# A change to a kernel

A Trainium2 kernel in raw Bass. Each change is traced through the code before it is run; then its result is given, and at the end why.

## The inputs

From the reference program:

~~~python
kernel_name = 'mk_decoder_preln_d2_seqx_r8_54b733'
~~~

The reference program's inputs, by name, type and shape:

~~~text
x: float32 [64, 64, 128]
ctx_1024: float32 [64, 64, 128]
mask_1x1xSxS2_bk0: bool [1, 1, 64, 64]
L0_attn_w_dw: float32 [128, 3]
L0_attn_w_pw: float32 [128, 128]
L0_attn_w_qkv: float32 [384, 128]
L0_attn_w_o: float32 [128, 128]
L0_attn_w_gate: float32 [128, 128]
L0_attn_b_gate: float32 [128]
L0_attn_ln_g: float32 [128]
L0_attn_ln_b: float32 [128]
L0_attn_w_moe_gate: float32 [4, 128]
L0_attn_w1: float32 [4, 512, 128]
L0_attn_b1: float32 [4, 512]
L0_attn_w2: float32 [4, 128, 512]
L0_attn_b2: float32 [4, 128]
L0_xattn_g1: float32 [128]
L0_xattn_b1: float32 [128]
L0_xattn_g2: float32 [128]
L0_xattn_b2: float32 [128]
L0_xattn_Wq: float32 [128, 1024]
L0_xattn_Wkv: float32 [128, 2048]
L0_xattn_Wout: float32 [1024, 128]
L0_ffn_router_w: float32 [8, 128]
L0_ffn_rg: float32 [8, 128, 512]
L0_ffn_ru: float32 [8, 128, 512]
L0_ffn_rd: float32 [8, 512, 128]
L0_ffn_sg: float32 [128, 1024]
L0_ffn_su: float32 [128, 1024]
L0_ffn_sd: float32 [1024, 128]
L1_attn_Wq: float32 [128, 128]
L1_attn_bq: float32 [128]
L1_attn_Wk: float32 [128, 128]
L1_attn_bk: float32 [128]
L1_attn_Wv: float32 [128, 128]
L1_attn_bv: float32 [128]
L1_attn_Wo: float32 [128, 128]
L1_attn_bo: float32 [128]
L1_xattn_Wq: float32 [128, 1024]
L1_xattn_Wk: float32 [128, 1024]
L1_xattn_Wv: float32 [128, 1024]
L1_xattn_Wo: float32 [1024, 128]
L1_xattn_rel_bias: float32 [16, 32]
L1_ffn_router_w: float32 [8, 128]
L1_ffn_router_b: float32 [8]
L1_ffn_expert_w: float32 [8, 128, 128]
L1_ffn_expert_b: float32 [8, 128]
~~~

## The kernel

This version passes the check below. Parts that the changes do not touch are left out, as marked.

~~~python
from contextlib import ExitStack
import concourse.bass as bass
from concourse import mybir
import numpy as np
F32 = mybir.dt.float32
U32 = mybir.dt.uint32
U8 = mybir.dt.uint8
ALU = mybir.AluOpType
ACT = mybir.ActivationFunctionType
AX = mybir.AxisListType
P = 128
D = 128
SEQ = 64
NSEQ = 64
TOKENS = NSEQ * SEQ
TILES = TOKENS // P
GT = 4
GROUPS = TILES // GT
GB = GT * P // SEQ
N = GT * P
H = 16
HP = H // 2
DH0 = D // H
DHX = 64
# ... lines 25 to 30 left out
CAP = max(int(1.25 * TOKENS / E1), 1)
# ... lines 32 to 38 left out
def stage_semaphore(nc, m, name):
    m.stage_semaphores.append(nc.alloc_semaphore(name=name))
    return m.stage_semaphores[-1]
# ... lines 42 to 45 left out
def over(ap, axis, count):
    shape = list(ap.shape)
    return ap.unsqueeze(axis).broadcast_to(shape[:axis] + [count] + shape[axis:])
def tiles_of(ap):
    return ap.rearrange("p (t n) -> p t n", n=P)
def seqs_of(ap):
    return ap.rearrange("p (b t) -> p b t", t=SEQ)
class Shared:
    pass
class NormSemaphores:
    def __init__(self, sem, name):
        self.sums = sem(name + "_sums")
        self.stats = sem(name + "_stats")
        self.var = sem(name + "_var")
        self.rstd = sem(name + "_rstd")
        self.normed = sem(name + "_normed")
def step_of(g, d):
    return g, d
def count(step, per, extra):
    g, d = step
    return per * g + (per * d + extra)
def reach(engine, sem, value):
    if not isinstance(value, int) or value > 0:
        engine.wait_ge(sem, value)
# ... lines 70 to 81 left out
def later(step, n):
    return step_of(step[0], step[1] + n)
def norm_stats(dve, m, step, src, sem, count_of_norms, before, tiles=2):
    total = tiles * count_of_norms
    for t in range(tiles):
        dve.bn_stats(m.bn[:, t, :], src(t)).then_inc(sem.sums, 1)
    dve.wait_ge(sem.sums, count(step, total, tiles * (before + 1)))
    dve.memset(m.spare[:], 0.0)
    for t in range(tiles):
        dve.bn_aggr(m.mean_var[:, t, :], m.bn[:, t, :]).then_inc(sem.stats, 1)
    dve.wait_ge(sem.stats, count(step, total, tiles * (before + 1)))
    dve.tensor_scalar(m.var_eps[:, 0:tiles], m.mean_var[:, 0:tiles, 1], LN_EPS, None, ALU.add).then_inc(sem.var, 1)
def norm_root(pool, m, step, sem, count_of_norms, before, tiles=2):
    pool.wait_ge(sem.var, count(step, count_of_norms, before + 1))
    pool.tensor_tensor(m.rstd[:, 0:tiles], m.var_eps[:, 0:tiles], m.minus_half[:, 0:tiles], ALU.pow).then_inc(sem.rstd, 1)
def norm_apply(dve, m, step, src, dst, sem, count_of_norms, before, tiles=2):
    dve.wait_ge(sem.rstd, count(step, count_of_norms, before + 1))
# ... lines 99 to 105 stand in the diff
    HIDS = E0 * F0
    OUTS = E0 * GT
    HL = HP // 2
    HALF = P // 2
    ROUNDS = GB // 2
    with ExitStack() as ctx:
        def sb(name, shape):
            return ctx.enter_context(nc.sbuf_tensor("la_" + name, shape, F32))
        def sem(name):
# ... lines 115 to 123 stand in the diff
        low = sb("low", [P, 2, N])
        phi = sb("phi", [P, 2, N])
        k_prefix = sb("k_prefix", [P, N])
        qk = sb("qk", [P, N])
# ... lines 128 to 144 left out
        FIRST, SECOND, THIRD, FOURTH = (m.bank(n) for n in range(4))
# ... lines 146 to 148 left out
        ln = NormSemaphores(sem, "ln")
        ln2 = NormSemaphores(sem, "ln2")
# ... lines 151 to 197 left out
        b2_added = sem("b2_added")
# ... lines 199 to 205 left out
        with nc.Block() as block:
            @block.sync
            def _(sp):
# ... lines 209 to 216 stand in the diff
                sp.dma_start(w["rel_bias"][:], dram["rel_bias"]).then_inc(m.loaded_biased, 16)
                sp.wait_ge(m.zeros_ready, 1)
# ... lines 219 to 222 left out
            def _(pe):
                pe.wait_ge(m.loaded_linear, 16)
                pe.wait_ge(m.ready_constants, m.ready_constants_all)
                def hidden(e, n):
# ... lines 227 to 232 stand in the diff
                def output(e, n, tiles):
                    if e is None:
# ... lines 235 to 268 left out
                def numerators(a, rd):
# ... lines 270 to 274 left out
                    for b in range(2):
                        at = SEQ * (2 * rd + b)
                        for up in range(2):
                            for j in range(J):
                                hp = 2 * j + up
# ... lines 280 to 285 stand in the diff
                        reach(pe, h2_ready, count(a, 1, 0))
                        for t in range(GT):
                            mm = pe.transpose(FIRST[:, P * t:P * t + P], xn[:, t, :], w["ident"][:])
# ... lines 289 to 291 left out
                    if a is not None:
                        pe.wait_ge(conv_part, count(a, 3, 3))
                        pe.matmul(SECOND, w["pw"][:], conv[:], start=True, stop=True).then_inc(pw_done, 1)
                    hidden(e, 4)
                    if a is not None:
                        pe.wait_ge(x1_ready, count(a, 1, 1))
                        for n, out in enumerate((FIRST, SECOND, THIRD, FOURTH)):
                            mm = pe.matmul(out, w["qk"][:, n, :], x1T[:], start=True, stop=True)
                        mm.then_inc(qk_done, 1)
                    for n in range(5, 8):
# ... lines 302 to 307 stand in the diff
                        for b in range(GB):
                            for par in range(2):
                                mm = pe.matmul(FIRST[SEQ * par:SEQ * par + SEQ, HP * DH0 * b:HP * DH0 * (b + 1)],
                                               x1T[:, SEQ * b:SEQ * b + SEQ], w["v0"][:, par, :], start=True, stop=True)
# ... lines 312 to 330 left out
                    if a is not None:
                        pe.wait_ge(delta_ready, count(a, 1, 1))
                        pe.wait_ge(den_ready, count(a, 1, 1))
                        pe.matmul(SECOND, w["gate"][:], delta[:], start=True, stop=True).then_inc(gate_done, 1)
                    numerators(a, 3)
                    hidden(e, 15)
# ... lines 337 to 350 stand in the diff
                        pe.wait_ge(ln2.normed, count(a, GT, GT))
                        for t in range(GT):
                            mm = pe.transpose(FIRST[:, P * t:P * t + P], xn2[:, t, :], w["ident"][:])
# ... lines 354 to 363 left out
            def _(act):
# ... lines 365 to 368 left out
                def activate(e, which):
                    if e is None:
                        return
                    for n in which:
# ... lines 373 to 375 left out
                        if n % F0 == 0:
# ... lines 377 to 382 stand in the diff
                        act.activation(hT[:], FIRST, ACT.Copy).then_inc(hT_ready, 1)
                    activate(e, range(8))
                    if e is not None:
                        act.wait_ge(gw_step, count(e, 5, 2))
                        act.activation(gw[:], gw[:], ACT.Exp).then_inc(gw_exp, 1)
# ... lines 388 to 393 stand in the diff
                        for par in range(2):
                            part = slice(SEQ * par, SEQ * par + SEQ)
                            src = FIRST[part].rearrange("p (b j u c) -> p b j u c", b=GB, u=2, c=DH0)
                            for up in range(2):
                                at = DH0 * (2 * up + par)
                                out = vheads[part].rearrange("p b (j u) f -> p b j u f", u=2)[:, :, :, up, at:at + DH0]
                                act.activation(out, src[:, :, :, up, :], ACT.Copy).then_inc(v_ready, 1)
                        act.wait_ge(phi_ready, count(a, 1, 1))
                        for par in range(2):
                            act.activation(kpar[:, :, par, :], seqs_of(phi[:, 1, :]), ACT.Copy,
                                           scale=w["parity"][:, par:par + 1]).then_inc(kpar_ready, 1)
                    activate(e, range(9, 16))
                    if a is not None:
                        act.wait_ge(gate_done, count(a, 1, 1))
                        act.activation(gate[:], SECOND, ACT.Tanh, bias=half_gate[:, 0:1], scale=0.5).then_inc(gate_ready, 1)
                        act.wait_ge(x2_turned, count(a, 1, 1))
                        act.activation(x2[:], tiles_of(FOURTH), ACT.Copy).then_inc(x2_ready, 1)
# ... lines 411 to 416 stand in the diff
                            .then_inc(h2_ready, 1)
                run_groups(act, body)
            @block.gpsimd
            def _(pool):
                pool.memset(vheads[:], 0.0).then_inc(zeroed, 1)
                pool.memset(delta[:], 0.0).then_inc(zeroed, 1)
                pool.wait_ge(m.ready_constants, m.ready_constants_all)
                pool.wait_ge(zeroed, 2)
# ... lines 425 to 430 stand in the diff
                    pool.tensor_tensor(seqs_of(delta[:])[:, :, 1:], x1[:, :, 1:], x1[:, :, :SEQ - 1],
                                       ALU.subtract).then_inc(delta_ready, 1)
                    if nxt is not None:
                        norm_root(pool, m, nxt, ln, 1, 0, GT)
# ... lines 435 to 447 left out
            def _(dve):
                dve.wait_ge(m.loaded_x, 16)
                def row(step):
                    return lambda t: m.X[:, bass.ds(count(step, GT, t), 1), :]
# ... lines 452 to 461 left out
                def body(a, e, nxt):
                    if a is not None:
                        dve.wait_ge(hT_ready, count(a, 1, 1))
                        h, y = seqs_of(hT[:]), seqs_of(conv[:])
                        dve.tensor_scalar(conv[:], hT[:], w["dw"][:, 2:3], None, ALU.mult).then_inc(conv_part, 1)
# ... lines 467 to 486 left out
                        if nxt is not None:
                            dve.wait_ge(hT_turned, count(a, 1, 1))
                            norm_apply(dve, m, nxt, row(nxt), lambda t: xn[:, t, :], ln, 1, 0, GT)
# ... lines 490 to 495 stand in the diff
                        dve.wait_ge(gw_step, count(e, 5, 3))
# ... lines 497 to 499 left out
                        dve.wait_ge(gw_step, count(e, 5, 5))
# ... lines 501 to 506 stand in the diff
                        dve.tensor_tensor_scan(k_prefix[:], w["not_first"][:], phi[:, 1, :], 0.0,
# ... lines 508 to 528 left out
                        dve.tensor_tensor(attnT[:], FIRST, rden[:], ALU.mult).then_inc(attn_ready, 1)
# ... lines 530 to 542 left out
                    if e is not None:
# ... lines 544 to 546 left out
                        dve.tensor_tensor(rows, tiles_of(THIRD), rows, ALU.add).then_inc(b2_added, 1)
                    if a is not None:
                        dve.wait_ge(logits_done, count(a, 1, 1))
                        lg = SECOND[:, 0:GT * E0].rearrange("p (t e) -> p t e", e=E0)
                        dve.tensor_reduce(top[:], lg, AX.X, ALU.max).then_inc(gw_step, 1)
# ... lines 552 to 555 left out
                norm_stats(dve, m, step_of(0, 0), row(step_of(0, 0)), ln, 1, 0, GT)
                norm_apply(dve, m, step_of(0, 0), row(step_of(0, 0)), lambda t: xn[:, t, :], ln, 1, 0, GT)
                dve.wait_ge(m.loaded_linear, 16)
                dve.wait_ge(m.ready_constants, m.ready_constants_all)
# ... lines 560 to 566 stand in the diff
    NS = 2 * P
    KEYS = 2 * SEQ
# ... lines 569 to 575 stand in the diff
    with ExitStack() as ctx:
        def sb(name, shape):
# ... lines 578 to 591 stand in the diff
        probsT = sb("probsT", [P, 2, UP * P])
        top = sb("top", [P, 4, UP])
        total = sb("total", [P, 4, UP])
# ... lines 595 to 608 stand in the diff
        q_ready = sem("q_ready")
        scores_done = sem("scores_done")
# ... lines 611 to 627 left out
        def exists(step):
            return not isinstance(step[0], int) or step[0] + step[1] >= 0
# ... lines 630 to 649 stand in the diff
                    for n, src in enumerate((cn, lat)):
                        for t in range(2):
                            mm = pe.transpose(bank(IN_BANK)[:, NS * n + P * t:NS * n + P * t + P], src[:, t, :],
                                              w["ident"][:])
                    mm.then_inc(kv_turned, 1)
                def turn_back(step, k):
                    pe.wait_ge(kvT_ready, count(step, 2, 2))
# ... lines 657 to 659 left out
                def projection(step, k, n):
                    if n == 0:
                        pe.wait_ge(kvT_ready, count(step, 2, 2))
# ... lines 663 to 696 left out
                def turn_share(share):
                    pe.wait_ge(lns.normed, count(share, 2, 2))
# ... lines 699 to 701 left out
                def body(step, k, ahead):
                    share = later(step, -LAG)
                    for s in range(UNITS if ahead >= 0 else 4):
# ... lines 705 to 722 left out
                            turn_back(later(step, 1), 1 - k)
                        if s == 7 and ahead >= 2:
# ... lines 725 to 750 stand in the diff
                def copy(step, k, n):
                    act.wait_ge(proj_done, count(step, PROJ, n + 1))
                    act.activation(qT[:, k, :, 2 * n:2 * n + 2, :].rearrange("p s a q -> p a s q"),
                                   bank(PROJ_BANK + n % 2).rearrange("p (a s q) -> p a s q", a=2, q=SEQ), ACT.Copy)\
                        .then_inc(q_ready, 1)
                def share_rows(share):
                    act.wait_ge(share_turned, count(share, 1, 1))
                    act.wait_ge(share_kept, count(share, 2, 2))
                    act.activation(shareT[:], tiles_of(bank(OUT_BANK)[:, NS:]), ACT.Copy).then_inc(shareT_ready, 1)
                def body(step, k, ahead):
                    share = later(step, -LAG)
                    for s in range(UNITS if ahead >= 0 else 4):
# ... lines 763 to 765 left out
                        if here and s >= 2 or before and s < 2:
# ... lines 767 to 769 left out
                            act.activation(probsT[:, u % 2], bank(TURN_BANK), ACT.Copy).then_inc(probsT_ready, 1)
# ... lines 771 to 774 left out
                        if here and s >= 3 or before and s < 3:
# ... lines 776 to 781 left out
                            act.activation(attnT[:, t, HP * half:HP * half + HP, SEQ * b:SEQ * b + SEQ],
                                           seqs_of(bank(ATTN_BANK)), ACT.Copy).then_inc(attn_ready, 1)
                        if ahead >= 1:
                            copy(later(step, 1), 1 - k, s)
# ... lines 786 to 800 stand in the diff
                def keep(share):
                    pool.wait_ge(shareT_ready, count(share, 1, 1))
# ... lines 803 to 807 left out
                def body(step, k, ahead):
                    for s in range(UNITS if ahead >= 0 else 1):
# ... lines 810 to 814 left out
                        if ahead >= 2 and s in (0, 1, 3):
                            norm_root(pool, m, later(step, 2), ln, NORMS, (0, 1, None, 2)[s])
                        if s == 3 and exists(later(step, -LAG)):
# ... lines 818 to 826 stand in the diff
                keep(step_of(0, STEPS - LAG))
# ... lines 828 to 834 stand in the diff
                    if part == 0:
                        dve.wait_ge(x_added, count(share, 1, 1))
                        dve.memset(m.spare[:], 0.0)
                        norm_stats(dve, m, share, rows, lns, 1, 0)
                    else:
                        reach(dve, share_turned, count(share, 1, 0))
                        dve.wait_ge(share_kept, count(share, 2, 2))
                        norm_apply(dve, m, share, rows, lambda t: share_n[:, t, :], lns, 1, 0)
# ... lines 843 to 865 stand in the diff
                        if here and s >= 1 or before and s < 1:
                            u = s - 1
                            dve.wait_ge(exp_ready, count(step, UNITS, u + 1))
                            dve.tensor_reduce(total[:, u % 4], probs[:, u % 4], AX.X, ALU.add).then_inc(sum_ready, 1)
                            dve.wait_ge(sum_ready, count(step, UNITS, u + 1))
                            dve.reciprocal(total[:, u % 4], total[:, u % 4]).then_inc(inverse_ready, 1)
                        if here:
                            scores = bank(s % 2).rearrange("p (h k) -> p h k", k=KEYS)
                            dve.wait_ge(scores_done, count(step, UNITS, s + 1))
                            dve.tensor_reduce(top[:, s % 4], scores, AX.X, ALU.max).then_inc(top_ready, 1)
# ... lines 876 to 879 left out
                        if s == 4 and before:
                            dve.wait_ge(out_done, count(step, 2, 0))
                            rows = m.X[:, bass.ds(count(step, 2, -2), 2), :]
# ... lines 883 to 898 stand in the diff
def routed_experts(nc, m):
    with ExitStack() as ctx:
        m.expert_weights = ctx.enter_context(nc.sbuf_tensor("expert_weights", [P, 2, 3 * FR * P], F32))
        m.expert_rows = ctx.enter_context(nc.sbuf_tensor("expert_rows", [P, 2, CT, D], F32))
        m.expert_loaded = [stage_semaphore(nc, m, "expert_loaded_" + name) for name in ("even", "odd")]
# ... lines 904 to 910 left out
def route_and_share(nc, m):
    w = m.w
    T = TILES
# ... lines 914 to 917 left out
    with ExitStack() as ctx:
        def sb(name, shape, dtype=F32):
            return ctx.enter_context(nc.sbuf_tensor("rt_" + name, shape, dtype))
        def sem(name):
            return stage_semaphore(nc, m, "rt_" + name)
# ... lines 923 to 930 left out
        first = sb("first", [P, T])
# ... lines 932 to 942 left out
        bank = m.bank
# ... lines 944 to 946 left out
        ln = NormSemaphores(sem, "ln")
# ... lines 948 to 964 left out
        with nc.Block() as block:
            @block.sync
            def _(sp):
                sp.dma_start(m.biased_weights[:], m.dram["biased"]).then_inc(m.loaded_biased, 16)
# ... lines 969 to 974 left out
            def _(pe):
                pe.wait_ge(m.loaded_shared, 32)
                def turn_last():
                    pe.wait_ge(ln.normed, LAST)
# ... lines 979 to 1052 left out
            def _(dve):
                def done(n):
# ... lines 1055 to 1199 left out
def run_experts(nc, m):
    HALF = CAP // 2
    UNITS = 2 * FR
    w = m.w
    with ExitStack() as ctx:
        def sb(name, shape):
            return ctx.enter_context(nc.sbuf_tensor("ex_" + name, shape, F32))
        def sem(name):
            return stage_semaphore(nc, m, "ex_" + name)
        gate_w, up_w, down_w = (m.expert_weights[:, :, FR * P * n:FR * P * (n + 1)].rearrange("p k (f c) -> p k f c", c=P)
                                for n in range(3))
        rows = m.expert_rows
# ... lines 1212 to 1215 left out
        bank = m.bank
# ... lines 1217 to 1311 left out
def biased_buffers(nc, m, ctx):
    b = Shared()
    INNER_TILES = 2
    def sb(name, shape, dtype=F32):
        return ctx.enter_context(nc.sbuf_tensor("ba_" + name, shape, dtype))
    def sem(name):
        return stage_semaphore(nc, m, "ba_" + name)
    b.scaled_mask = sb("scaled_mask", [P, SEQ])
    b.bias = sb("bias", [P, HP, SEQ])
    b.xn = sb("xn", [P, 4, D])
# ... lines 1322 to 1325 left out
    b.ln = NormSemaphores(sem, "ln")
# ... lines 1327 to 1334 left out
def causal_attention(nc, m, biased):
    w = m.w
    STEPS = TILES // 2
    NS = 2 * P
    SB = NS // SEQ
# ... lines 1340 to 1348 left out
    with ExitStack() as ctx:
        def sb(name, shape):
            return ctx.enter_context(nc.sbuf_tensor("ca_" + name, shape, F32))
        def sem(name):
            return stage_semaphore(nc, m, "ca_" + name)
# ... lines 1354 to 1356 left out
        xn = sb("xn", [P, 2, D])
# ... lines 1358 to 1371 left out
        bank = m.bank
        TURN_BANK, ATTN_BANK, QK_BANK, ROW_BANK = 4, 5, 6, 7
        ln = NormSemaphores(sem, "ln")
# ... lines 1375 to 1422 left out
        with nc.Block() as block:
# ... lines 1424 to 1440 left out
            def _(pe):
# ... lines 1442 to 1478 left out
                def next_inputs():
                    pe.wait_ge(biased.ln.normed, 2 * NEXT_NORMS)
                    pe.wait_ge(biased.proj_even, 6)
                    for n in range(2):
                        for t in range(2):
                            src = m.C[:, 2 + t, :] if n else biased.xn[:, t, :]
# ... lines 1485 to 1772 left out
                def row(step):
                    return lambda t: m.X[:, bass.ds(count(step, 2, t), 1), :]
# ... lines 1775 to 1799 left out
                def normed(step):
                    reach(dve, hT_turned, count(step, 1, 0))
                    norm_apply(dve, m, step, row(step), lambda t: xn[:, t, :], ln, 1, 0)
# ... lines 1803 to 1861 left out
def biased_attention(nc, m, b):
    w = m.w
    STEPS = TILES // 2
    NS = 2 * P
# ... lines 1866 to 1870 left out
    NORMS = 4
    LEAD = 3
    LAG = 2
    with ExitStack() as ctx:
        def sb(name, shape, dtype=F32):
            return ctx.enter_context(nc.sbuf_tensor("ba_" + name, shape, dtype))
        def sem(name):
            return stage_semaphore(nc, m, "ba_" + name)
        scaled_mask, bias, xn, inT = b.scaled_mask, b.bias, b.xn, b.inT
        topT = sb("topT", [P, 2, P])
        rows = sb("rows", [P, 2, D])
# ... lines 1882 to 1889 left out
        bank = m.bank
        TURN_BANK, ATTN_BANK, OUT_BANK = 7, 3, 5
        ln, bias_ready, in_turned, in_ready = b.ln, b.bias_ready, b.in_turned, b.in_ready
# ... lines 1893 to 1929 left out
        with nc.Block() as block:
            @block.tensor
            def _(pe):
                pe.wait_ge(m.loaded_biased, 32)
                pe.wait_ge(m.loaded_top, 16)
                def turn_inputs(step):
                    pe.wait_ge(ln.normed, count(step, NORMS, NORMS))
                    pe.wait_ge(rows_ready, count(step, 1, -1))
                    copied(pe, step, -2)
                    for n, src in enumerate((xn, rows)):
                        for t in range(2):
                            mm = pe.transpose(proj_bank(0)[:, NS * n + P * t:NS * n + P * t + P], src[:, t, :],
                                              w["ident"][:])
                    mm.then_inc(in_turned, 1)
# ... lines 1944 to 2052 left out
            def _(act):
                def inputs(step):
                    act.wait_ge(in_turned, count(step, 1, 1))
                    act.activation(inT[:].rearrange("p a n -> p (a n)"), proj_bank(0), ACT.Copy).then_inc(in_ready, 1)
# ... lines 2057 to 2098 left out
            def _(pool):
                pool.wait_ge(m.loaded_ctx, 16)
                def inputs(step):
                    norm_root(pool, m, step, ln, 1, 0, NORMS)
                    reach(pool, in_turned, count(step, 1, 0))
                    pool.tensor_copy(rows[:], m.C[:, bass.ds(count(step, 2, 0), 2), :]).then_inc(rows_ready, 1)
# ... lines 2105 to 2138 left out
            def _(dve):
                dve.wait_ge(m.loaded_top, 16)
                def row(step):
                    def tile(t):
                        src = later(step, -2 - LAG) if t >= 2 else step
                        if isinstance(step[0], int):
                            src = step_of(0, min(max(src[0] + src[1], 0), STEPS - 1))
                        return m.X[:, bass.ds(count(src, 2, t % 2), 1), :]
                    return tile
# ... lines 2148 to 2152 left out
                def normed(step, tiles):
                    top = later(step, -2 - LAG)
                    dve.wait_ge(ln.rstd, count(step, 1, 1))
                    if 0 in tiles:
                        if isinstance(step[0], int) and step[0] + step[1] >= STEPS:
                            return
                        reach(dve, in_turned, count(step, 1, 0))
                    if 2 in tiles and exists(top):
                        reach(dve, top_turned, count(top, 1, 0))
                    for t in tiles:
                        dve.tensor_scalar(xn[:, t, :], row(step)(t), m.mean_var[:, t, 0:1], m.rstd[:, t:t + 1],
                                          ALU.subtract, ALU.mult).then_inc(ln.normed, 1)
# ... lines 2165 to 2221 left out
def top_expert(nc, m):
# ... lines 2223 to 2225 left out
    with ExitStack() as ctx:
        def sb(name, shape, dtype=F32):
            return ctx.enter_context(nc.sbuf_tensor("te_" + name, shape, dtype))
        def sem(name):
            return stage_semaphore(nc, m, "te_" + name)
# ... lines 2231 to 2233 left out
        first = sb("first", [P, TILES])
# ... lines 2235 to 2239 left out
        bank = m.bank
# ... lines 2241 to 2259 left out
        with nc.Block() as block:
# ... lines 2261 to 2269 left out
            def _(pe):
# ... lines 2271 to 2289 left out
                def bias(g):
# ... lines 2291 to 2331 left out
            def _(pool):
                for n in range(TILES // 2):
# ... lines 2334 to 2343 left out
                    pool.tensor_tensor(m.X[:, t:t + 1, :], m.X[:, t:t + 1, :], buf[:, 0:1, :], ALU.add).then_inc(pool_added, 1)
            @block.vector
            def _(dve):
                def route():
                    lg = m.top_logits
                    dve.tensor_reduce(top[:], lg[:], AX.X, ALU.max).then_inc(routed, 1)
# ... lines 2350 to 2352 left out
                    dve.tensor_reduce(top[:], prob[:], AX.X, ALU.max).then_inc(routed, 1)
                    dve.tensor_reduce(total[:], prob[:], AX.X, ALU.add).then_inc(routed, 1)
# ... lines 2355 to 2361 left out
                    dve.tensor_reduce(first[:], prob[:], AX.X, ALU.max).then_inc(routed, 1)
                    dve.tensor_tensor(top[:], top[:], total[:], ALU.mult).then_inc(routed, 1)
                    dve.wait_ge(routed, 8)
                    dve.tensor_tensor(chosen[:], prob[:], over(first[:], 2, E1), ALU.is_equal).then_inc(reduced, 1)
# ... lines 2366 to 2369 left out
                def add_experts(n):
# ... lines 2371 to 2377 left out
                    row = m.X[:, t, :]
                    dve.tensor_tensor(row, row, summed[:, n % 2, :], ALU.add).then_inc(added, 1)
                route()
                for g in range(GROUPS):
# ... lines 2382 to 2385 left out
                    dve.tensor_tensor(rows, tiles_of(bank(BIAS_BANK + g % 2)), rows, ALU.add).then_inc(bias_added, 1)
# ... lines 2387 to 2403 left out
def decoder(nc, dram, out):
    with ExitStack() as ctx:
# ... lines 2406 to 2408 left out
        def sb(name, shape, dtype=F32):
            return ctx.enter_context(nc.sbuf_tensor(name, shape, dtype))
        def sem(name):
            return ctx.enter_context(nc.semaphore(name))
        m.X = sb("X", [P, TILES, D])
        m.C = sb("C", [P, TILES, D])
        m.ps = ctx.enter_context(nc.psum_tensor("ps", [P, 8, 512], F32))
        m.bank = lambda n: m.ps[:, n, :]
# ... lines 2417 to 2431 left out
        m.dram, m.out = dram, out
# ... lines 2433 to 2436 left out
        packed = {}
# ... lines 2438 to 2456 left out
        m.packed, m.zeros = packed, zeros
# ... lines 2458 to 2462 left out
        m.loaded_latent = sem("loaded_latent")
        m.loaded_ctx = sem("loaded_ctx")
        m.loaded_latent_all = 16
# ... lines 2466 to 2474 left out
        with nc.Block() as block:
            @block.sync
            def _(sp):
                x_rows = dram["x"].rearrange("(t p) d -> p t d", p=P)
                sp.dma_start(m.X[:, 0:GT, :], x_rows[:, 0:GT, :]).then_inc(m.loaded_x, 16)
                sp.dma_start(packed["constants"][:], dram["constants"]).then_inc(m.loaded_constants, 16)
                sp.dma_start(packed["linear"][:], dram["linear"]).then_inc(m.loaded_linear, 16)
                sp.dma_start(m.X[:, GT:, :], x_rows[:, GT:, :]).then_inc(m.loaded_x_rest, 16)
            @block.gpsimd
# ... lines 2484 to 2491 stand in the diff
            biased = biased_buffers(nc, m, both)
# ... lines 2493 to 2521 left out
def bucket_rows():
# ... lines 2523 to 2530 left out
    row = np.arange(P)[:, None, None]
# ... lines 2532 to 2588 left out
        rows = 1 if pack == "rows" else P
        arrays[pack] = np.concatenate([per[pack][name].reshape(rows, -1) for name, _ in parts], axis=1)
    return arrays
def kernel(**inputs):
# ... lines 2593 to 2597 left out
    dram = {name: nc.dram_tensor(name + "_dram", x.shape, mybir.dt.from_np(x.dtype), kind="ExternalInput").ap()
# ... lines 2599 to 2603 left out
~~~

## The check

Each version is built for the chip and then run in the instruction-level simulator with its race detector on. The run must end, and the outputs must be finite and agree with the reference within bounds. A version can fail by a data race, a semaphore race, a deadlock, NaN or inf, wrong values, a read of memory that it has not written, or a refusal by the build. The simulator fills memory that was never written with NaN and refuses most reads of bytes that still belong to an earlier tile. The race detector takes semaphore waits and drains, with what follows from them, as order. Queue order serves between TensorE's matmuls and transposes, except in the row-tile case below; on another engine it does not order a compute instruction's write after an earlier compute instruction's read, whatever the distance. It also counts as data races, when nothing orders them, two engines on one PSUM bank and 32-partition quadrant, reads included; two matmuls from different row tiles of one tiling mode into one bank and quadrant; and two Pool instructions in which different Q7 cores both read or both write the same 16 partitions, the cores being counted from each operand's start partition. A wait on an engine's compute instruction covers its earlier compute instructions. Most reads of SBUF or PSUM bytes last written under another tensor's name are refused, padding included.

## Change 1, to the kernel above

~~~diff
--- before.py
+++ after.py
@@ -99,7 +99,55 @@
     for t in range(tiles):
         dve.tensor_scalar(dst(t), src(t), m.mean_var[:, t, 0:1], m.rstd[:, t:t + 1],
                           ALU.subtract, ALU.mult).then_inc(sem.normed, 1)
-def linear_attention(nc, m):
+def latent_buffers(nc, m, ctx):
+    l = Shared()
+    l.SB = 2 * P // SEQ
+    l.NORMS = 3
+    l.FOLDS = 4
+    def sb(name, shape):
+        return ctx.enter_context(nc.sbuf_tensor("xa_" + name, shape, F32))
+    def sem(name):
+        return stage_semaphore(nc, m, "xa_" + name)
+    l.cn = sb("cn", [P, 2, D])
+    l.xn = sb("xn", [P, 2, D])
+    l.lat = sb("lat", [P, 2, D])
+    l.kvT = sb("kvT", [P, 2, l.SB, 2 * SEQ])
+    l.ln = NormSemaphores(sem, "ln")
+    l.kv_turned = sem("kv_turned")
+    l.kvT_ready = sem("kvT_ready")
+    l.qk_folded = sem("qk_folded")
+    l.qk_fold_ready = sem("qk_fold_ready")
+    l.vo_folded = sem("vo_folded")
+    l.vo_fold_ready = sem("vo_fold_ready")
+    l.qk_fold = m.packed["latent"][:, 4:4 + H * D].rearrange("p (h d) -> p h d", d=D)
+    l.vo_fold = m.packed["latent"][:, 4 + H * D:4 + 2 * H * D].rearrange("p (h d) -> p h d", d=D)
+    return l
+def latent_norm(dve, m, l, step, part):
+    def row(x):
+        return lambda t: x[:, bass.ds(count(step, 2, t), 1), :]
+    if part == 1:
+        reach(dve, l.kv_turned, count(step, 1, 0))
+        norm_apply(dve, m, step, row(m.C), lambda t: l.cn[:, t, :], l.ln, l.NORMS, 0)
+    if part == 2:
+        norm_apply(dve, m, step, row(m.X), lambda t: l.xn[:, t, :], l.ln, l.NORMS, 1)
+    if part == 4:
+        norm_apply(dve, m, step, lambda t: l.xn[:, t, :], lambda t: l.lat[:, t, :], l.ln, l.NORMS, 2)
+    if part == 0:
+        norm_stats(dve, m, step, row(m.C), l.ln, l.NORMS, 0)
+    if part == 1:
+        norm_stats(dve, m, step, row(m.X), l.ln, l.NORMS, 1)
+    if part == 3:
+        dve.wait_ge(l.ln.normed, count(step, 2 * l.NORMS, 4))
+        norm_stats(dve, m, step, lambda t: l.xn[:, t, :], l.ln, l.NORMS, 2)
+def latent_inputs(act, m, l, step, k, bank):
+    NS = 2 * P
+    act.wait_ge(l.kv_turned, count(step, 1, 1))
+    for n in range(2):
+        act.activation(l.kvT[:, k, :, SEQ * n:SEQ * n + SEQ],
+                       seqs_of(bank[:, NS * n:NS * n + NS]), ACT.Identity,
+                       bias=m.w["x_affine"][:, 2 * n + 1:2 * n + 2], scale=m.w["x_affine"][:, 2 * n:2 * n + 1])\
+            .then_inc(l.kvT_ready, 1)
+def linear_attention(nc, m, latent):
     w = m.w
     J = H // 4
     FJ = D // J
@@ -115,9 +163,9 @@
             return stage_semaphore(nc, m, "la_" + name)
         xn = sb("xn", [P, GT, D])
         hT = sb("hT", [P, N])
-        conv = sb("conv", [P, N])
+        conv = latent.kvT[:, 0].rearrange("p s n -> p (s n)")
         x1T = sb("x1T", [P, N])
-        delta = sb("delta", [P, N])
+        delta = latent.kvT[:, 1].rearrange("p s n -> p (s n)")
         by_cos = sb("by_cos", [P, 2, N])
         by_sin = sb("by_sin", [P, 2, N])
         rot = sb("rot", [P, 2, N])
@@ -209,8 +257,8 @@
                 packed, dram = m.packed, m.dram
                 sp.dma_start(packed["moe"][:], dram["moe"]).then_inc(m.loaded_moe, 16)
                 sp.dma_start(packed["rows"][:], dram["rows"]).then_inc(m.loaded_moe, 16)
+                sp.dma_start(packed["latent"][:], dram["latent"]).then_inc(m.loaded_latent, 16)
                 sp.dma_start(m.C[:], dram["ctx"].rearrange("(t p) d -> p t d", p=P)).then_inc(m.loaded_ctx, 16)
-                sp.dma_start(packed["latent"][:], dram["latent"]).then_inc(m.loaded_latent, 16)
                 sp.dma_start(packed["later_constants"][:], dram["later_constants"]).then_inc(m.loaded_shared, 16)
                 sp.dma_start(packed["shared"][:], dram["shared"]).then_inc(m.loaded_shared, 16)
                 sp.dma_start(packed["causal"][:], dram["causal"]).then_inc(m.loaded_causal, 16)
@@ -227,6 +275,7 @@
                     if e is not None:
                         if is_first(e) and n == 0:
                             pe.wait_ge(m.loaded_moe, 32)
+                            pe.wait_ge(latent.vo_fold_ready, latent.FOLDS)
                         reach(pe, hid_ready, count(e, HIDS, n - 1))
                         pe.matmul(HIDDEN[n % 2], w["w1"][:, n // F0, n % F0, :], h2T[:], start=True, stop=True)\
                             .then_inc(hid_done, 1)
@@ -280,6 +329,22 @@
                                 mm = pe.matmul(FIRST[FJ * j:FJ * j + FJ, at:at + SEQ], vheads[:, 2 * rd + b, hp, :],
                                                scores[:, rd % 2, hp // HL, b, hp % HL, :], start=(up == 0), stop=(up == 1))
                     mm.then_inc(num_done, 1)
+                def fold(left, right, done, free):
+                    for n in range(latent.FOLDS // 2):
+                        if free is not None:
+                            pe.wait_ge(free, 2 * n + 2)
+                        for i in range(4):
+                            for par in range(2):
+                                rows = slice(HALF * par, HALF * par + HALF)
+                                mm = pe.matmul(m.bank(4 + 2 * n + par)[:, P * i:P * i + P], left[rows, 4 * n + i, :],
+                                               right[rows, 4 * n + i, :], start=True, stop=True)
+                        mm.then_inc(done, 1)
+                def turn_latent(step, out):
+                    pe.wait_ge(latent.ln.normed, count(step, 2 * latent.NORMS, 2 * latent.NORMS))
+                    for n, src in enumerate((latent.cn, latent.lat)):
+                        for t in range(2):
+                            mm = pe.transpose(out[:, P * (2 * n + t):P * (2 * n + t) + P], src[:, t, :], w["ident"][:])
+                    mm.then_inc(latent.kv_turned, 1)
                 def body(a, e, nxt):
                     if a is not None:
                         pe.wait_ge(ln.normed, count(a, GT, GT))
@@ -302,6 +367,8 @@
                         hidden(e, n)
                     output(e, 0, (0, 1))
                     output(e, 0, (2, 3))
+                    if a is None:
+                        turn_latent(step_of(0, 0), FIRST)
                     hidden(e, 8)
                     if a is not None:
                         pe.wait_ge(rope_part, count(a, 2, 2))
@@ -337,14 +404,21 @@
                     if a is not None:
                         pe.wait_ge(attn_ready, count(a, 1, 1))
                         pe.matmul(THIRD, w["o0"][:], attnT[:], start=True, stop=True).then_inc(out_done, 1)
+                    if e is None:
+                        pe.wait_ge(m.loaded_latent, m.loaded_latent_all)
+                        fold(w["xqT"], w["xkT"], latent.qk_folded, None)
                     output(e, 2, (0, 1))
                     if a is not None:
                         pe.wait_ge(x2T_ready, count(a, 1, 1))
                         for t in range(GT):
                             mm = pe.transpose(FOURTH[:, P * t:P * t + P], x2T[:, P * t:P * t + P], w["ident"][:])
                         mm.then_inc(x2_turned, 1)
+                    if e is None:
+                        fold(w["xvT"], w["xo"], latent.vo_folded, latent.qk_fold_ready)
                     turn_gates(e)
                     output(e, 2, (2, 3))
+                    if a is None:
+                        turn_latent(step_of(0, 1), FOURTH)
                     output(e, 3, (0, 1))
                     output(e, 3, (2, 3))
                     if a is not None:
@@ -377,6 +451,12 @@
                             reach(act, expert_done, count(e, 2 * E0, 2 * (n // F0) - 2))
                         act.activation(hid[:, n // F0 % 2, n % F0, :], HIDDEN[n % 2], ACT.Silu,
                                        bias=w["b1"][:, n:n + 1]).then_inc(hid_ready, 1)
+                def copy_fold(fold, done, ready):
+                    heads = fold.rearrange("p (g i a) d -> p g a i d", i=4, a=2)
+                    for g in range(2):
+                        act.wait_ge(done, 2)
+                        for par in range(2):
+                            act.activation(heads[:, g, par], tiles_of(m.bank(4 + 2 * g + par)), ACT.Copy).then_inc(ready, 1)
                 def body(a, e, nxt):
                     if a is not None:
                         act.wait_ge(hT_turned, count(a, 1, 1))
@@ -388,6 +468,8 @@
                     if a is not None:
                         act.wait_ge(low_ready, count(a, 1, 1))
                         act.activation(low[:], low[:], ACT.Exp).then_inc(exp_ready, 1)
+                    if a is None:
+                        latent_inputs(act, m, latent, step_of(0, 0), 0, FIRST)
                     activate(e, range(8, 9))
                     if a is not None:
                         act.wait_ge(v_done, count(a, 1, 1))
@@ -411,6 +493,11 @@
                     if e is not None:
                         act.wait_ge(gw_turned, count(e, 1, 1))
                         act.activation(gwT[:], THIRD[0:GT * E0, 0:P], ACT.Copy).then_inc(gwT_ready, 1)
+                    if e is None:
+                        copy_fold(latent.qk_fold, latent.qk_folded, latent.qk_fold_ready)
+                        copy_fold(latent.vo_fold, latent.vo_folded, latent.vo_fold_ready)
+                    if a is None:
+                        latent_inputs(act, m, latent, step_of(0, 1), 1, FOURTH)
                     if a is not None:
                         act.wait_ge(h2_turned, count(a, 1, 1))
                         act.activation(h2T[:], FIRST, ACT.Identity, bias=w["ln_b"][:, 0:1], scale=w["ln_g"][:, 0:1])\
@@ -425,6 +512,9 @@
                 norm_root(pool, m, step_of(0, 0), ln, 1, 0, GT)
                 def body(a, e, nxt):
                     if a is None:
+                        for first in range(2):
+                            for n in range(latent.NORMS):
+                                norm_root(pool, m, step_of(0, first), latent.ln, latent.NORMS, n)
                         return
                     pool.wait_ge(x1_ready, count(a, 1, 1))
                     x1 = seqs_of(x1T[:])
@@ -490,6 +580,11 @@
                         dve.wait_ge(exp_ready, count(a, 1, 1))
                         dve.scalar_tensor_tensor(out=phi[:], in0=rot[:], scalar=0.0, in1=low[:],
                                                  op0=ALU.max, op1=ALU.add).then_inc(phi_ready, 1)
+                    if a is None:
+                        dve.wait_ge(m.loaded_ctx, 16)
+                        dve.wait_ge(b2_added, 1)
+                        for part in range(5):
+                            latent_norm(dve, m, latent, step_of(0, 0), part)
                     if e is not None:
                         dve.wait_ge(gw_exp, count(e, 1, 1))
                         dve.tensor_reduce(gsum[:], gw[:], AX.X, ALU.add).then_inc(gw_step, 1)
@@ -501,6 +596,8 @@
                         dve.wait_ge(x2_added, count(e, 1, 1))
                     if a is None:
                         add_expert(e, 0)
+                        for part in range(5):
+                            latent_norm(dve, m, latent, step_of(0, 1), part)
                         add_expert(e, 1)
                     else:
                         dve.wait_ge(phi_ready, count(a, 1, 1))
@@ -560,7 +657,7 @@
                 dve.tensor_scalar(half_gate[:], w["b_gate"][:], 0.5, None, ALU.mult).then_inc(half_ready, 1)
                 run_groups(dve, body)
                 dve.wait_ge(b2_added, GROUPS)
-def latent_attention(nc, m):
+def latent_attention(nc, m, latent):
     w = m.w
     STEPS = TILES // 2
     SB = 2 * P // SEQ
@@ -569,7 +666,6 @@
     UNITS = 8
     UP = HP // 2
     PROJ = HP
-    FOLDS = 4
     NORMS = 3
     LEAD = 2
     LAG = 2
@@ -578,14 +674,10 @@
             return ctx.enter_context(nc.sbuf_tensor("xa_" + name, shape, F32))
         def sem(name):
             return stage_semaphore(nc, m, "xa_" + name)
-        qk_fold = sb("qk_fold", [P, H, D])
-        vo_fold = sb("vo_fold", [P, H, D])
-        cn = sb("cn", [P, 2, D])
+        qk_fold, vo_fold = latent.qk_fold, latent.vo_fold
+        cn, xn, lat, kvT = latent.cn, latent.xn, latent.lat, latent.kvT
         share_n = sb("share_n", [P, 2, D])
         shareT = sb("shareT", [P, 2, P])
-        xn = sb("xn", [P, 2, D])
-        lat = sb("lat", [P, 2, D])
-        kvT = sb("kvT", [P, 2, SB, KEYS])
         kv = sb("kv", [P, 2, SB, D])
         qT = sb("qT", [P, 2, SB, H, SEQ])
         probs = sb("probs", [P, 4, UP, KEYS])
@@ -595,14 +687,8 @@
         attnT = sb("attnT", [P, 2, H, P])
         bank = m.bank
         TURN_BANK, ATTN_BANK, OUT_BANK, PROJ_BANK, IN_BANK = 2, 3, 4, 5, 7
-        ln = NormSemaphores(sem, "ln")
+        ln, kv_turned, kvT_ready = latent.ln, latent.kv_turned, latent.kvT_ready
         lns = NormSemaphores(sem, "lns")
-        qk_folded = sem("qk_folded")
-        qk_fold_ready = sem("qk_fold_ready")
-        vo_folded = sem("vo_folded")
-        vo_fold_ready = sem("vo_fold_ready")
-        kv_turned = sem("kv_turned")
-        kvT_ready = sem("kvT_ready")
         kv_turned_back = sem("kv_turned_back")
         kv_ready = sem("kv_ready")
         proj_done = sem("proj_done")
@@ -630,20 +716,9 @@
         def unit(u):
             n = u % UNITS
             return n // 2, n % 2
-        def fold_part(fold, n):
-            return fold[:].rearrange("p (g i a) d -> p a g i d", i=4, a=2)[:, n // 2, n % 2]
         with nc.Block() as block:
             @block.tensor
             def _(pe):
-                pe.wait_ge(m.loaded_latent, m.loaded_latent_all)
-                def fold(left, right, done):
-                    for i in range(4):
-                        for n in range(FOLDS):
-                            par, hp = n // 2, 4 * (n % 2) + i
-                            rows = slice(DHX * par, DHX * par + DHX)
-                            mm = pe.matmul(bank(n)[:, P * i:P * i + P], left[rows, hp, :], right[rows, hp, :],
-                                           start=True, stop=True)
-                    mm.then_inc(done, 1)
                 def turn_inputs(step):
                     pe.wait_ge(ln.normed, count(step, 2 * NORMS, 2 * NORMS))
                     reach(pe, kv_ready, count(step, 1, 0))
@@ -725,26 +800,12 @@
                             turn_inputs(later(step, 2))
                         if s == 7:
                             project(step, 0)
-                fold(w["xqT"], w["xkT"], qk_folded)
-                turn_inputs(step_of(0, 0))
-                pe.wait_ge(qk_fold_ready, FOLDS)
-                fold(w["xvT"], w["xo"], vo_folded)
                 for n in range(PROJ):
                     projection(step_of(0, 0), 0, n)
                 turn_back(step_of(0, 0), 0)
-                turn_inputs(step_of(0, 1))
-                pe.wait_ge(vo_fold_ready, FOLDS)
                 run_steps(pe, STEPS, body, lead=LEAD)
             @block.scalar
             def _(act):
-                act.wait_ge(m.loaded_latent, m.loaded_latent_all)
-                def inputs(step, k):
-                    act.wait_ge(kv_turned, count(step, 1, 1))
-                    for n in range(2):
-                        act.activation(kvT[:, k, :, SEQ * n:SEQ * n + SEQ],
-                                       seqs_of(bank(IN_BANK)[:, NS * n:NS * n + NS]), ACT.Identity,
-                                       bias=w["x_affine"][:, 2 * n + 1:2 * n + 2], scale=w["x_affine"][:, 2 * n:2 * n + 1])\
-                            .then_inc(kvT_ready, 1)
                 def rows(step, k):
                     act.wait_ge(kv_turned_back, count(step, 1, 1))
                     act.activation(kv[:, k].rearrange("p s d -> p (s d)"), bank(IN_BANK), ACT.Copy).then_inc(kv_ready, 1)
@@ -786,15 +847,10 @@
                         if s == 4 and ahead >= 1:
                             rows(later(step, 1), 1 - k)
                         if s == 7 and ahead >= 2:
-                            inputs(later(step, 2), k)
-                act.wait_ge(qk_folded, 1)
-                for n in range(FOLDS):
-                    act.activation(fold_part(qk_fold, n), tiles_of(bank(n)), ACT.Copy).then_inc(qk_fold_ready, 1)
-                inputs(step_of(0, 0), 0)
+                            latent_inputs(act, m, latent, later(step, 2), k, bank(IN_BANK))
                 for n in range(PROJ):
                     copy(step_of(0, 0), 0, n)
                 rows(step_of(0, 0), 0)
-                inputs(step_of(0, 1), 1)
                 run_steps(act, STEPS, body, lead=LEAD)
             @block.gpsimd
             def _(pool):
@@ -818,9 +874,6 @@
                             keep(later(step, -LAG))
                         if s == 5 and not is_first(step):
                             norm_root(pool, m, later(step, -1), lns, 1, 0)
-                for first in range(2):
-                    for n in range(NORMS):
-                        norm_root(pool, m, step_of(0, first), ln, NORMS, n)
                 pool.tensor_copy(m.pool_spare[:, 0, :], m.minus_half[:]).then_inc(keep_begun, 1)
                 pool.tensor_copy(m.pool_spare[:, 1, :], m.minus_half[:]).then_inc(share_kept, 2)
                 run_steps(pool, STEPS, body, lead=LEAD)
@@ -828,7 +881,6 @@
                 pool.wait_ge(share_kept, 2 * STEPS)
             @block.vector
             def _(dve):
-                dve.wait_ge(m.loaded_ctx, 16)
                 def normed_share(share, part):
                     def rows(t):
                         return m.X[:, bass.ds(count(share, 2, t), 1), :]
@@ -843,23 +895,6 @@
                         at = bass.ds(count(share, 2, 0), 2)
                         dve.tensor_copy(m.share_var[:, at], m.mean_var[:, 0:2, 1]).then_inc(noted, 1)
                         dve.tensor_copy(m.share_rstd[:, at], m.rstd[:, 0:2]).then_inc(noted, 1)
-                def normed(step, part):
-                    def row(x):
-                        return lambda t: x[:, bass.ds(count(step, 2, t), 1), :]
-                    if part == 1:
-                        reach(dve, kv_turned, count(step, 1, 0))
-                        norm_apply(dve, m, step, row(m.C), lambda t: cn[:, t, :], ln, NORMS, 0)
-                    if part == 2:
-                        norm_apply(dve, m, step, row(m.X), lambda t: xn[:, t, :], ln, NORMS, 1)
-                    if part == 4:
-                        norm_apply(dve, m, step, lambda t: xn[:, t, :], lambda t: lat[:, t, :], ln, NORMS, 2)
-                    if part == 0:
-                        norm_stats(dve, m, step, row(m.C), ln, NORMS, 0)
-                    if part == 1:
-                        norm_stats(dve, m, step, row(m.X), ln, NORMS, 1)
-                    if part == 3:
-                        dve.wait_ge(ln.normed, count(step, 2 * NORMS, 4))
-                        norm_stats(dve, m, step, lambda t: xn[:, t, :], ln, NORMS, 2)
                 def body(step, k, ahead):
                     for s in range(UNITS if ahead >= 0 else 5):
                         here, before = ahead >= 0, not is_first(step)
@@ -883,16 +918,9 @@
                             dve.tensor_tensor(rows, bank(OUT_BANK)[:, 0:NS].rearrange("p (t n) -> p t n", n=P), rows,
                                               ALU.add).then_inc(x_added, 1)
                         if ahead >= 2 and s < 5:
-                            normed(later(step, 2), s)
+                            latent_norm(dve, m, latent, later(step, 2), s)
                         if here and before and s in (5, 6):
                             normed_share(later(step, -1), s - 5)
-                for first in range(2):
-                    for part in range(5):
-                        normed(step_of(0, first), part)
-                    if first == 0:
-                        dve.wait_ge(vo_folded, 1)
-                        for n in range(FOLDS):
-                            dve.tensor_copy(fold_part(vo_fold, n), tiles_of(bank(n))).then_inc(vo_fold_ready, 1)
                 run_steps(dve, STEPS, body, lead=LEAD)
                 dve.wait_ge(x_added, STEPS)
                 dve.wait_ge(noted, 2 * (STEPS - 1))
@@ -2484,8 +2512,10 @@
             def _(pool):
                 pool.memset(zeros[:], 0.0).then_inc(m.zeros_ready, 1)
                 pool.memset(m.minus_half[:], -0.5).then_inc(power_ready, 1)
-        linear_attention(nc, m)
-        latent_attention(nc, m)
+        with ExitStack() as first:
+            latent = latent_buffers(nc, m, first)
+            linear_attention(nc, m, latent)
+            latent_attention(nc, m, latent)
         routed_experts(nc, m)
         reuse_semaphores(nc, m)
         with ExitStack() as both:
~~~

### Trace

1. Hunks in order.
- New `latent_buffers`: tensors `xa_cn`, `xa_xn`, `xa_lat`, `xa_kvT`, `ln` and six fold/turn semaphores; `qk_fold` and `vo_fold` become views of `packed["latent"]`.
- `latent_norm` and `latent_inputs` are moved out of the latent stage.
- `conv` and `delta` become `kvT[:, 0]` and `kvT[:, 1]`.
- The latent DMA goes ahead of the ctx DMA.
- PE: `hidden` waits `vo_fold_ready`; `fold` on banks 4..7; `turn_latent` into FIRST and FOURTH.
- ACT: `copy_fold` and two `latent_inputs`. Pool: six roots. DVE: two sets of five norm parts.
- `latent_attention` loses its prologue folds, norms, turns and two DMA waits. `decoder` wraps both stages in a stack.

2. Shapes. `l.SB` = 256 // 64 = 4, so `kvT` is [128, 2, 4, 128]. `kvT[:, 0]` flattens to 512 = N, which suits `conv` and `delta`, and both are one contiguous 2 KiB run. `seqs_of` gives 8 × 64. Writers and readers in both stages go through the one tensor `xa_kvT`, so no bytes change name. The linear stage loses 4 KiB and gains 4 + 3 KiB; the latent stage loses two 8 KiB folds. The total cannot be formed from the printed lines.

3. Fold indexing. Old bank n held par = n // 2 and hp = 4(n % 2) + i, stored at head 8g + 2i + a. New bank 4 + 2g + par holds hp = 4g + i, and `heads[:, g, par]` is again head 8g + 2i + par. For g = 1, par = 0, i = 3: hp 7, bank 6, head 14 = 2·7. Source and destination are both [128, 4, 128]. The mapping is unchanged.

4. Does a fold copy overwrite weights still to be read? `qk_fold` covers columns 4..2051, `vo_fold` 2052..4099. Each of xqT, xkT, xvT, xo is 8 × 128 = 1024 columns, and `x_affine` is indexed 0..3. If the pack has that order, qk copies overwrite only xqT/xkT. The pack order is in left-out lines; the sizes fit exactly. ACT does `act.wait_ge(done, 2)` even for g = 0, so all sixteen matmuls of that product are finished before the first overwrite. The vo matmuls may run beside the qk copies, but on the other half. The vo copies wait for `vo_folded` = 2. The aliasing holds on those waits.

5. Fold banks. qk: n = 0 writes banks 4, 5, n = 1 writes 6, 7, then `qk_folded` = 2. ACT copies 4, 5 (`qk_fold_ready` 1, 2), then 6, 7 (3, 4). PE vo n = 0 does `pe.wait_ge(free, 2)` before banks 4, 5; n = 1 waits 4 before 6, 7. So PE never shares a bank with the ACT read. Row tiles: rows 0..63 go only to even banks, rows 64..127 only to odd ones, so no bank gets both row tiles within a fold. The next printed user, `hidden(e, 0)`, waits `vo_fold_ready` ≥ 4, reached by the four vo copies. Whether the first group's scores also touch banks 4..7 is in left-out lines; printed attention work is on FIRST..FOURTH.

6. Can the first body stall? PE: out_done, wait for the latent DMA, qk fold, `x2T_ready`, x2 turn, then vo fold waiting for ACT. ACT: gate, x2 copy after `x2_turned`, then the qk copy, whose `qk_folded` precedes it on PE. Then the vo copy, then `h2_turned`. PE needs `ln2.normed` after the vo fold, and DVE gets its `x2_ready` from ACT before the copies. No cycle.

7. Last body, DVE step (0,0). X tiles 0..3 belong to group 0, and `dve.wait_ge(b2_added, 1)` waits for that group's last printed addition. `m.C` is covered by `loaded_ctx`. Counts: sums 2, 4, 6; `rstd` 1, 2, 3 from Pool's three roots; part 3 waits `normed` ≥ 4 (parts 1 and 2 give 2 + 2); the end is 6. Step (0,1): sums 8, 10, 12, part 3 waits 10, the end is 12. PE waits 6 and 12. All match.

8. Same-engine overwrites on DVE, where queue order does not help a write after a read. Does `bn_aggr` overwrite `m.mean_var` while the previous group's `norm_apply` still reads it? `dve.wait_ge(sem.sums, ...)` stands between, and waiting for the newer `bn_stats` covers every earlier DVE instruction. `m.bn` was last read by a `bn_aggr` awaited through `sem.stats`. Pool's write of `m.rstd` waits `sem.var`, raised after that same sums wait. `xn` at step (0,1), part 2, follows part 0's sums wait. `cn` and `lat` are read by PE, and part 1 reaches `kv_turned` ≥ 1 first.

9. kvT against conv and delta. ACT writes slot 0 after `kv_turned` 1. PE signals it after its `pw` and `gate` matmuls of group 7, and after waiting on a DVE norm that follows DVE's work on group 7. Pool's `delta` write was awaited by PE through `delta_ready`. Slot 1 comes later still. Pool's zero columns are no longer needed once no group uses `delta`. This ordering is transitive and complete.

10. PSUM FIRST: its last user is the h2 transpose, read by ACT into h2T, which `hidden(e, 0)` must have before it runs (that wait is left out). FOURTH was read by the ACT x2 copy, queued before that h2T copy and so covered by the same wait. Gates and bias use THIRD, logits SECOND. Step 0 and step 1 use different banks, so the second turn need not await the first copy.

11. Last-body deadlock check. DVE's first five parts need only Pool. PE reaches turn 0 after `output(e, 0, (2, 3))`, needing activations 0..3 of ACT's first eight. ACT's `gw_exp` comes before it waits for `kv_turned`, so DVE goes on to `add_expert(e, 0)`, then waits `kv_turned` ≥ 1, which PE gives without `add_expert(e, 1)`. PE's second turn waits `normed` 12, which needs only Pool and DVE once DVE is past `add_expert(e, 0)` and `kv_turned` ≥ 1. ACT waits for it after `gwT`, and PE does `turn_gates` before it. All progress.

12. Removed waits in the latent stage. PE waited `loaded_latent` in the first linear body; ACT inherits it through `qk_folded`; DVE waited `loaded_ctx` in the last. PE holds `vo_fold_ready` 4, which covers ACT's earlier qk copies. The projection still waits `kvT_ready` ≥ 2, and `turn_back` does likewise. Later steps start from `kv_turned` = 2 and `kvT_ready` = 4, as before. Semaphore names move with their owner; none is allocated twice.

13. Operands. The Trainium skill's page "PSUM — Partial Sum Buffer" bars GpSimd and DMA from PSUM; the new PSUM readers are ACT only, each within one bank. Pool's new roots are on SBUF. The transposes are fp32 128 × 128 into one bank.

14. Weighing. No printed line gives a fault. The riskiest access is ACT writing `qk_fold` over the packed weights PE is reading, closed by `act.wait_ge(done, 2)` for both halves. What remains is the unseen pack order, early use of banks 4..7, and 3 KiB of space. The forecast is a pass.

Verdict before the run: it passes the check (chance of passing: 83 in 100).

### Result

The version passed the check. It also gave the right result on a Trainium2 chip.

## Why change 1 passed

A near version failed with a data race:

~~~text
RaceCondition: Single-core race (core 0)
WRITE(pack_latent) without proper synchronization with prior op READ(pack_latent) which is PE instruction #137, but this WRITE is only synchronized with PE instructions through #136.
Prior Instruction I-252 :  PE Matmult wait:S[xa_qk_fold_ready]>=4 out=[dt.float32@ps_set+3072:[[4096, 128], [1, 128]]] in=[dt.float32@pack_latent_set+3588:[[4100, 64], [1, 128]], dt.float32@pack_latent_set+2564:[[4100, 64], [1, 128]]] start_tensor_calc=True stop_tensor_calc=True tile_size=(64, 128) tile_position=(0, 0) 
[cut]
~~~

From that version to this one:

~~~diff
--- before.py
+++ after.py
@@ -455,5 +455,5 @@
                     heads = fold.rearrange("p (g i a) d -> p g a i d", i=4, a=2)
                     for g in range(2):
-                        act.wait_ge(done, 2 if ready is latent.qk_fold_ready else g + 1)
+                        act.wait_ge(done, 2)
                         for par in range(2):
                             act.activation(heads[:, g, par], tiles_of(m.bank(4 + 2 * g + par)), ACT.Copy).then_inc(ready, 1)
~~~

The tightest spot is `copy_fold`, which writes results over the packed weights that PE still reads. The `vo_fold` view starts at column 2052. Its g = 0 copies write heads 0..7, columns 2052..3075. These are exactly the eight left blocks of the second product, of which PE's n = 1 matmuls still need blocks 4..7. `act.wait_ge(done, 2)` holds both halves until the n = 1 group has signalled, so all sixteen matmuls have completed before the first overwrite.

The near version waited `g + 1` for this fold, so one signal let its g = 0 copies start. The message shows the result: I-252 waits `xa_qk_fold_ready` >= 4, writes at ps+3072 (bank 6), and reads columns 2564 and 3588. That is n = 1, i = 0, par = 0, with 2564 = 2052 + 4·128, inside the range being overwritten. The write is ordered only through PE #136, and the read is #137. The message names the read; that the writer is ACT's g = 0 copy is likely, from the one differing line.

The deciding rule comes from the message: a write must be ordered after another engine's earlier read. The code gives the overlap.

The trace in hindsight. The forecast was right. Step 4 decided it: it named the overwrite and quoted the wait that the near version weakens.

Step 1 miscounts: the latent stage loses three DMA waits, not two (PE and ACT on `loaded_latent`, DVE on `loaded_ctx`); step 12 accounts for all three. A second false number is in step 11: "needing activations 0..3 of ACT's first eight". `hidden(e, 7)` stands before the turn and waits for `hid_ready` count 6 of the group, so activations 0..5 are needed; the progress argument survives.

Left-out lines carried step 2 (space total), step 4 (pack order), step 5 (early use of banks 4..7) and step 10 (the `hidden(e, 0)` wait). The result settles space and, for the check, the bank use. The message's columns 2564 and 3588 confirm that the second product's operands occupy 2052..4099. For FIRST and FOURTH, printed `reach(pe, hid_ready, ...)` also orders the turns after ACT's earlier copies.

To carry over. When a result buffer is laid over its own source operands, compute which columns each partial copy writes and which later matmuls still read, then check that the copy's wait covers the last such matmul and not merely the group that produced its data.
